# A change to a kernel

A Trainium2 kernel in raw Bass. Each change is traced through the code before it is run; then its result is given, and at the end why.

## The inputs

From the reference program:

~~~python
kernel_name = 'mk_seq_preln_d2_jaxref_r8_2e0dbc'
~~~

The reference program's inputs, by name, type and shape:

~~~text
L0_attn_x: float32 [4, 1024, 128]
L0_attn_Wq: float32 [128, 128]
L0_attn_bq: float32 [128]
L0_attn_Wk: float32 [128, 128]
L0_attn_bk: float32 [128]
L0_attn_Wv: float32 [128, 128]
L0_attn_bv: float32 [128]
L0_attn_Wo: float32 [128, 128]
L0_attn_bo: float32 [128]
L0_ffn_Wr: float32 [128, 8]
L0_ffn_br: float32 [8]
L0_ffn_W1: float32 [8, 128, 128]
L0_ffn_b1: float32 [8, 128]
L0_ffn_W2: float32 [8, 128, 128]
L0_ffn_b2: float32 [8, 128]
L1_attn_Wq: float32 [128, 128]
L1_attn_Wk: float32 [128, 128]
L1_ffn_weight: float32 [128, 128]
L1_ffn_disha: float32 [64, 128]
~~~

## The kernel

This version passes the check below. Parts that the changes do not touch are left out, as marked.

~~~python
from collections import deque
from contextlib import ExitStack
import numpy as np
import concourse.bass as bass
from concourse import mybir
F32 = mybir.dt.float32
BF16 = mybir.dt.bfloat16
U32 = mybir.dt.uint32
ALU = mybir.AluOpType
ACT = mybir.ActivationFunctionType
AX = mybir.AxisListType
P = 128
B, S, D = 4, 1024, 128
H, HD = 16, 8
E, CAP = 8, B * S // 8
TILES = B * S // P
CH = 4
CW = CH * P
CHUNKS = TILES // CH
EPS = 1e-5
GH = 4
NG = B * H // GH
KB = S // P
QC = S // CW
NPROD = 6
Q_PART = (0, 1, 2, 0, 1, 0)
K_PART = (0, 0, 0, 1, 1, 2)
BIASROWS, MAXROWS = 6, 2
AROWS = NPROD * HD + BIASROWS
# ... lines 30 to 36 stand in the diff
    return (np.ascontiguousarray(a, np.float32).view(np.uint32) & np.uint32(0xFFFF0000)).view(np.float32)
def constants():
    pos = np.arange(S) - S // 2
    slopes = np.power(np.float32(2.0 ** (-8.0 / H)), np.arange(1, H + 1, dtype=np.float32)).astype(np.float32)
    s0 = top(slopes)
    s1 = top(slopes - s0)
    s2 = top(slopes - s0 - s1)
    krows = np.ones((BIASROWS + MAXROWS, S), np.float32)
    qrows = np.zeros((2, BIASROWS, GH, QC, 2, CW), np.float32)
# ... lines 46 to 51 left out
    r, k = np.arange(P)[:, None] % 64, np.arange(P)[None, :]
    idm = np.stack([r + 64 * a == k for a in range(2)], 1)
    after = np.stack([np.where(k > r + 64 * a, FILL, 0.0) for a in range(2)], 1)
    ahead = np.stack([np.where(r + 64 * a > k, FILL, 0.0) for a in range(2)], 1)
    at = np.arange(P) % 32
    sel = np.zeros((H, CHUNKS, CHUNKS, P), np.float32)
# ... lines 58 to 64 stand in the diff
        "c_identb": bf16_bits(np.eye(P)),
        "c_masks": bf16_bits(np.stack([idm, after, ahead], 1).reshape(P, 6 * P)),
        "c_ident": np.eye(P, dtype=np.float32),
        "c_sel": sel.reshape(P, CHUNKS * P),
# ... lines 69 to 75 stand in the diff
def attention_units():
    out = []
    for slot, c in enumerate(range(QC - 1, -1, -1)):
        last = CH * (c + 1)
        mixed = [kb for pair in zip(range(last // 2), range(last - 1, last // 2 - 1, -1)) for kb in pair]
        for kb in mixed:
            d = kb - CH * c
            q0 = P * max(d, 0)
            out.append((slot, c, kb, q0, CW - q0, d >= 0))
    return out
def max_units():
    out = []
    for slot, c in enumerate(range(QC - 1, -1, -1)):
        for t in range(CH * c, CH * c + CH):
            for kc in range(c + 1):
                w = min(CW, P * (t + 1) - CW * kc)
                for pairs in ([(0, 1)] if 2 * w <= CW else [(0,), (1,)]):
                    out.append((slot, t, kc, w, pairs))
    return out
UNITS = attention_units()
NU = len(UNITS)
FIRST = [min(u for u in range(NU) if UNITS[u][0] == s) for s in range(QC)]
# ... lines 98 to 100 left out
NM = len(MAXUNITS)
# ... lines 102 to 105 left out
VGROUP = 1
def exp_items(u):
    return [(u, BOTH)] if 2 * UNITS[u][4] <= CW else [(u, PAIR), (u, NEAR), (u, FAR)]
# ... lines 109 to 111 left out
    slot, t, kc, w, pairs = MAXUNITS[k]
# ... lines 113 to 115 left out
def plan():
    SEM, DRAIN, COPY, CUT, HOP, MASK = 60, 170, 260, 500, 2600, 660
# ... lines 118 to 127 left out
    while s_todo or a_todo or v_todo or t_todo:
        ways = []
        if s_todo:
            n, u, heads = s_todo[0]
            g, slot = n * NU + u, UNITS[u][0]
            if (n, slot) in rows_end and (g < NPROBS or g - NPROBS in pv_end):
# ... lines 134 to 143 left out
                banks = range(head, head + len(heads))
                ready = max([ring_free[i] for i in banks] + [rows_end[n, slot] if u in FIRST else 0])
# ... lines 146 to 150 left out
        if v_todo:
            n, u = v_todo[0]
            if (n, u + VGROUP - 1) in probs_done:
                ready = max(probs_done[n, u + i] for i in range(VGROUP))
                if u in FIRST:
                    ready = max(ready, o_end.get(n * QC + UNITS[u][0] - 1, 0))
# ... lines 157 to 162 left out
        if kind == "S":
            n, u, heads = s_todo.popleft()
            g, w = n * NU + u, UNITS[u][4]
            banks = range(head, head + len(heads))
# ... lines 167 to 181 left out
        elif kind == "A":
# ... lines 183 to 193 left out
        elif kind == "V":
# ... lines 195 to 206 left out
        else:
# ... lines 208 to 215 left out
            rows_end[n, slot] = act + HOP
    return order, exps_end, turn_use
ORDER, EXPS_END, TURN = plan()
def build(nc, x, Wq, bq, Wk, bk, Wv, bv, Wo, bo, Wr, br, W1, b1, W2, b2, W1q, W1k, Wf, disha, consts, out):
    ctx = ExitStack()
    with ctx:
        def sb(name, shape, dt=F32):
            return ctx.enter_context(nc.sbuf_tensor(name, shape, dt))
        def sem(name):
            return ctx.enter_context(nc.semaphore(name))
        bank2 = [ctx.enter_context(nc.psum_tensor(f"bank2_{i}", [P, 2 * CW], F32)) for i in range(2)]
        ring = ctx.enter_context(nc.psum_tensor("ring", [P, RING * CW], F32))
        sums = ctx.enter_context(nc.psum_tensor("sums", [P, CW], F32))
        half = [bank2[0][:, 0:CW], bank2[0][:, CW:2 * CW], bank2[1][:, 0:CW], bank2[1][:, CW:2 * CW]]
        b0, b1_, b2_ = (ring[:, CW * i:CW * i + CW] for i in range(RING))
        b3 = sums[:, :]
        q_dram = nc.dram_tensor("q_rows", (NG, 2, 2, NPROD, HD, S), BF16).ap()
# ... lines 233 to 239 stand in the diff
        half_pow = sb("half_pow", [P, TILES // 2])
        wq, wk, wv = sb("wq", [P, D]), sb("wk", [P, D]), sb("wv", [P, D])
        bqc, bkc = sb("bqc", [P, 1]), sb("bkc", [P, 1])
# ... lines 243 to 249 stand in the diff
            w1=sb("w1", [P, E, D]), w2=sb("w2", [P, E, D]), b1c=sb("b1c", [P, E]), b2b=sb("b2b", [P, E, D]),
            w1q=sb("w1q", [P, D]), w1k=sb("w1k", [P, D]), wf=sb("wf", [P, D]), dis=sb("dis", [P, D]))
        ot = sb("sums_in", [P, B, S])
        den = sb("denominators", [P, B, P])
        wts_in, xb_ready, bob_in = sem("wts_in"), sem("xb_ready"), sem("bob_in")
        o_in = [sem(f"o_in{b}") for b in range(B)]
        rden_ready = sem("rden_ready")
        def load_later_weights(queue):
            loads = [(w["wo"][H * d:H * d + H, :], Wo.rearrange("(h d) n -> d h n", d=HD)[d]) for d in range(HD)]
            loads += [(w["wr"][:, :], Wr), (w["brb"][:, :], br.partition_broadcast(P)), (w["rank"][:, :], consts["c_rank"]),
                      (w["sel"][:, :, :].rearrange("p c m -> p (c m)"), consts["c_sel"]),
                      (w["incl"][:, :], consts["c_incl"].bitcast(BF16)), (w["ones"][:, :], consts["c_ones"].bitcast(BF16)),
                      (w["samet"][:, :], consts["c_samet"]),
# ... lines 263 to 266 left out
            loads += [(w["dis"][rd * i:rd * i + rd, :], disha) for i in range(D // rd)]
            for dst, src in loads:
                queue.dma_start(dst, src).then_inc(wts_in, 16)
            queue.dma_start(w["b1c"][:, :], b1.rearrange("e f -> f e"), allow_slow_non_contiguous=True).then_inc(wts_in, 16)
        NLATER = HD + 13 + D // disha.shape[0] + 1
        def load_sums(sp, b):
            groups = slice(b * H // GH, (b + 1) * H // GH)
            sp.dma_start(ot[:, b, :], o_dram[groups, :, 0:HD].rearrange("g i r s -> r (g i) s")).then_inc(o_in[b], 16)
            sp.dma_start(den[:, b, :],
                         o_dram[groups, :, HD].rearrange("g i (j q) -> (g i) j q", q=P)).then_inc(o_in[b], 16)
# ... lines 277 to 283 stand in the diff
        def asb(name, shape, dt=F32):
            return att.enter_context(nc.sbuf_tensor(name, shape, dt))
        NBUF = H // GH
        v_all = asb("v_all", [P, NG, KB, GH, HD + 1])
        q_op = asb("q_operand", [P, NBUF, QC, 2, CW], BF16)
        k_op = asb("k_operand", [P, NBUF, 2, S], BF16)
        parts_out = [sem(f"parts_out{b}") for b in range(B)]
        NSTORE = 2 * 2 * NPROD
        NLOAD = 2 * (QC + 1)
        op_in = [sem(f"op_in{i}") for i in range(NBUF)]
        rows_in = sem("rows_in")
        NCONST = 6
        def load_operands(sp, n):
# ... lines 297 to 299 left out
            for h in range(2):
                rows = slice(64 * h, 64 * h + HD * NPROD)
                for c in range(QC):
                    sp.dma_start(q_op[rows, buf, c, :, :],
                                 q_dram[n, h, :, :, :, CW * c:CW * c + CW].rearrange("j p d s -> (p d) j s")).then_inc(op_in[buf], 16)
                sp.dma_start(k_op[rows, buf, :, :],
                             k_dram[n, h].rearrange("j p d s -> (p d) j s")).then_inc(op_in[buf], 16)
        with att:
            probs = asb("probs", [P, NPROBS, 2, 2, CW])
            xn = ot[:, :, :].rearrange("p b (u d) -> p (b u) d", d=D)
            stats = asb("stats0", [P, B, KB, 6])
            mv = asb("mv0", [P, B, KB, 2])
            ve = asb("ve0", [P, B, KB])
            rs = asb("rs0", [P, B, KB])
            nt = asb("nt0", [P, 2, KB])
            nm = asb("nm0", [P, B, KB])
            full, rest, xt = probs[:, 0], probs[:, 1], probs[:, 2, 0]
            late = (rows[:, :, :].rearrange("p u f -> p (u f)")[:, 0:3 * S].bitcast(BF16)
                    .rearrange("p (z a f) -> p z a f", z=2, a=3))
            parts = [asb(f"qk_parts{b}", [P, 2, 3, S], BF16) for b in range(B - 1)] + [late]
            bsc = asb("bsc", [P, 2])
            norm_in, var_ready, pow_ready, xn_ready = sem("norm_chain"), sem("var_ready"), sem("pow_ready"), sem("xn_ready")
            xt_psum, xt_ready, qk_psum, v_psum = sem("xt_psum"), sem("xt_ready"), sem("qk_psum"), sem("v_psum")
            bias_ready, hi_ready, parts_ready = sem("bias_ready"), sem("hi_ready"), sem("parts_ready")
            mid_ready, v_ready, ones_ready = sem("mid_ready"), sem("v_ready"), sem("ones_ready")
            half_ready = sem("half_ready")
            NW = 4
            NB = 3
            bias_in, xn_by_act, moments_ready = (sem(n) for n in ("bias_in", "xn_by_act", "moments_ready"))
            ON_DVE = KB // CH
# ... lines 330 to 333 left out
            def prepare_sync(sp):
                for b in range(B):
                    sp.dma_start(xn[:, b * KB:(b + 1) * KB, :],
                                 x[b].rearrange("(u p) d -> p u d", p=P)).then_inc(x_in[b], 16)
                sp.dma_start(identb[:, :], consts["c_identb"].bitcast(BF16)).then_inc(const_in, 16)
                sp.dma_start(masks[:, :, :, :].rearrange("p k a q -> p (k a q)"),
                             consts["c_masks"].bitcast(BF16)).then_inc(const_in, 16)
                for h in range(2):
                    sp.dma_start(q_op[64 * h + HD * NPROD:64 * h + AROWS, :, :, :, :].rearrange("r n c p f -> r (n c p f)"),
                                 consts["c_qrows"].bitcast(BF16)[h]).then_inc(const_in, 16)
                    sp.dma_start(k_op[64 * h + HD * NPROD:64 * h + SROWS, :, :, :].rearrange("r n p s -> r (n p) s"),
                                 consts["c_krows"].bitcast(BF16).unsqueeze(1)
                                 .to_broadcast([BIASROWS + MAXROWS, 2 * NBUF, S])).then_inc(const_in, 16)
# ... lines 347 to 351 left out
            def store(sp, k, job):
                b, c = k // QC, k % QC
                to = slice(CW * c, CW * c + CW)
                if job == 0:
                    sp.wait_ge(parts_ready, 2 * (k + 1))
                    sp.wait_ge(mid_ready, 2 * (k + 1))
                    sp.wait_ge(hi_ready, 2 * (k + 1))
                z, p = job // NPROD, job % NPROD
                rows, part = ((q_dram, Q_PART), (k_dram, K_PART))[z]
                sp.dma_start(rows[4 * b:4 * b + 4, :, :, p, :, to].rearrange("g h j d s -> (g h j) d s"),
# ... lines 362 to 368 stand in the diff
            def load_residuals(sp, s):
                if s == 0:
                    sp.wait_ge(parts_out[B - 1], 16 * NSTORE)
                sp.dma_start(rows[:, KB * s:KB * s + KB, X1:X1 + D],
                             x[s].rearrange("(u p) d -> p u d", p=P)).then_inc(xres_in, 16)
            def prepare_gpsimd(pool):
                nc.gpsimd.memset(half_pow[:, :], -0.5).then_inc(half_ready, 1)
                nc.gpsimd.memset(v_all[:, :, :, :, HD:HD + 1], 1.0).then_inc(ones_ready, 1)
                pool.wait_ge(half_ready, 1)
                def power(b):
                    pool.wait_ge(var_ready, b + 1)
                    nc.gpsimd.tensor_tensor(rs[:, b, :], ve[:, b, :], half_pow[:, 0:KB], ALU.pow).then_inc(pow_ready, 1)
                power(0)
                power(1)
                for k in range(CHUNKS):
                    if k % 2 == 0 and k // 2 + 2 < B:
                        power(k // 2 + 2)
                    for z in range(2):
                        pool.wait_ge(mid_ready, 2 * k + z + 1)
                        to = slice(CW * (k % 2), CW * (k % 2) + CW)
                        nc.gpsimd.tensor_tensor(parts[k // 2][:, z, 2, to], rest[:, k % 2, z, :],
                                                parts[k // 2][:, z, 1, to], ALU.subtract).then_inc(parts_ready, 1)
            def prepare_vector(dve):
# ... lines 392 to 396 left out
                def moments(b):
                    dve.wait_ge(x_in[b], 16)
                    for i in range(KB):
                        last = nc.vector.bn_stats(stats[:, b, i, :], xn[:, KB * b + i, :])
                    link(last)
                    for i in range(KB):
# ... lines 403 to 413 left out
                def norm_rows(k):
                    b = k // 2
                    dve.wait_ge(moments_ready, b + 1)
                    for u in range(CH * k, CH * k + CH):
                        last = nc.vector.tensor_scalar(xn[:, u, :], xn[:, u, :], rs[:, b, u % KB:u % KB + 1],
                                                       nm[:, b, u % KB:u % KB + 1], ALU.mult, ALU.add)
# ... lines 420 to 479 left out
            def prepare_scalar(act):
                act.dma_start(ident[:, :], consts["c_ident"]).then_inc(w_in, 16)
# ... lines 482 to 497 left out
                def norm_rows(k):
                    b = k // 2
                    act.wait_ge(moments_ready, b + 1)
                    for u in range(CH * k, CH * k + CH):
                        last = nc.scalar.activation(xn[:, u, :], xn[:, u, :], ACT.Identity,
                                                    bias=nm[:, b, u % KB:u % KB + 1],
                                                    scale=rs[:, b, u % KB:u % KB + 1])
                    last.then_inc(xn_by_act, 1)
                take(0)
                for k in range(CHUNKS):
                    if ON_DVE <= k + 1 + 1 < CHUNKS or k == 0:
                        for kk in range(ON_DVE, 2 + 1) if k == 0 else (k + 1 + 1,):
                            norm_rows(kk)
                    if k + 1 < CHUNKS:
                        take(k + 1)
                    for z, ps in enumerate((psQ, psK)):
# ... lines 514 to 516 left out
                        to = slice(CW * (k % 2), CW * (k % 2) + CW)
# ... lines 518 to 526 left out
            osum = asb("osum", [P, QC, CW])
            m_in = [sem(f"m_in{j}") for j in range(QC)]
            o_out = [sem(f"o_out{j}") for j in range(QC)]
            a_fill, a_read, ring_fill, ring_read = (sem(n) for n in ("a_fill", "a_read", "ring_fill", "ring_read"))
            cut_chain, cut_ready, low_ready = sem("cut_chain"), sem("cut_ready"), sem("low_ready")
            o_clear, masked, pv_done, o_ready = (sem(n) for n in ("o_clear", "masked", "pv_done", "o_ready"))
# ... lines 533 to 538 left out
            def _(sp):
# ... lines 540 to 543 left out
                        for m in range(MAXROWS):
                            r = (h * MAXROWS + m) * 2 * CH
                            dst = q_op[64 * h + AROWS + m:64 * h + AROWS + m + 1, n % NBUF, c, :, :]
                            sp.dma_start(dst.rearrange("o p (t q) -> o (p t) q", q=P),
                                         mrows[r:r + 2 * CH, slot, :]).then_inc(m_in[slot], 16)
                prepare_sync(sp)
# ... lines 550 to 556 stand in the diff
                    if kind == "A" and jobs:
                        store(sp, *jobs.popleft())
                    elif kind == "A" and n >= 5 and args[0] % 8 == 4 and clears:
                        clear_slots(sp, clears.popleft())
                    if kind == "S" and n not in begun:
                        begun.add(n)
                        if 7 <= n < 7 + B:
# ... lines 564 to 572 left out
                    if kind == "O":
# ... lines 574 to 576 left out
                        for i in range(GH):
                            sp.dma_start(o_dram[n, i, :, CW * c:CW * c + CW],
                                         osum[32 * i:32 * i + HD + 1, slot, :]).then_inc(o_out[slot], 16)
                    elif kind == "T":
# ... lines 581 to 583 left out
                load_sums(sp, B - 1)
            @block.tensor
            def _(pe):
                prepare_tensor(pe)
                pe.wait_ge(v_ready, CHUNKS)
                pe.wait_ge(hi_ready, 2 * CHUNKS)
                pe.wait_ge(const_in, 16 * NCONST)
                def max_scores(n, k):
# ... lines 592 to 599 left out
                    if diag:
                        for a in range(2):
                            for h in range(2):
                                rows = slice(64 * h, 64 * h + 64)
                                ends = ps[:, h, 0:w * len(pairs)].rearrange("p (j f) -> p j f", f=w)[:, :, w - P + 64 * a:w]
                                nc.tensor.matmul(ends, masks[rows, 0, a, :],
                                                 masks[rows, 1, a:a + 1, 64 * a:P].to_broadcast([64, len(pairs), P - 64 * a]),
                                                 start=a == 0, stop=False, skip_group_check=True)
                    for j, p in enumerate(pairs):
                        for h in range(2):
                            rows = slice(64 * h, 64 * h + AROWS)
# ... lines 611 to 623 left out
                def scores(n, u, heads, use):
# ... lines 625 to 631 left out
                    for bank, (h, pairs) in enumerate(heads, bank0):
                        rows = slice(64 * h, 64 * h + SROWS)
# ... lines 634 to 645 left out
                def weighted_sums(n, u):
# ... lines 647 to 654 left out
                    for i in range(GH):
                        last = nc.tensor.matmul(psO[32 * i:32 * i + HD + 1, q0:q0 + w], v_all[:, n, kb, i, :],
                                                probs[:, u % NPROBS, i // 2, i % 2, 0:w], start=u in FIRST, stop=u in LAST,
                                                tile_position=(0, 32 * i))
# ... lines 659 to 669 left out
            def _(dve):
                prepare_vector(dve)
                dve.wait_ge(hi_ready, 2 * CHUNKS)
                nc.vector.memset(psO, 0.0).then_inc(o_clear, 1)
                for n in range(NG):
                    if n >= 2:
                        dve.wait_ge(cut_ready, QC * (n - 1))
                    for k, (slot, t, kc, w, pairs) in enumerate(MAXUNITS):
                        dve.wait_ge(a_fill, n * NM + k + 1)
                        src = psA[(n * NM + k) % 2][:, :, 0:w * len(pairs)].rearrange("p h (j f) -> p h j f", f=w)
# ... lines 680 to 685 left out
                for b in range(B - 1):
                    dve.wait_ge(o_in[b], 32)
                    nc.vector.reciprocal(den[:, b, :], den[:, b, :]).then_inc(rden_ready, 1)
            @block.scalar
            def _(act):
                def exps(n, u, heads, use):
# ... lines 692 to 697 left out
                    src = psS[:, bank:bank + len(heads), 0:w * len(pairs)].rearrange("p k (j f) -> p k j f", f=w)
                    dst = probs[:, u % NPROBS, h0:h0 + len(heads), pairs[0]:pairs[-1] + 1, 0:w]
                    nc.scalar.activation(dst, src, ACT.Exp).then_inc(ring_read, 1)
# ... lines 701 to 713 left out
                for kind, n, *args in ORDER:
                    if kind == "S":
                        exps(n, *args)
                    elif kind == "T":
                        maxima_rows(n, *args)
                    elif kind == "O":
                        sums_out(n, *args)
            @block.gpsimd
            def _(pool):
                links = [0]
                def mask(n, u):
                    pool.wait_ge(ring_read, EXPS_END[n, u])
                    tri = probs[:, u % NPROBS, :, :, 0:P].rearrange("p h j q -> p (h j) q")
                    nc.gpsimd.affine_select(out=tri, in_=tri, compare_op=ALU.is_ge, fill=0.0, base=0,
# ... lines 728 to 737 left out
                        first = low_max[:, n % 2, :, :]
                    nc.gpsimd.tensor_copy(hi, first).then_inc(cut_chain, 1)
                    links[0] += 1
                    pool.wait_ge(cut_chain, links[0])
                    nc.gpsimd.tensor_tensor(mid, first, hi, ALU.subtract).then_inc(cut_ready, 1)
                def add_bias(j):
# ... lines 744 to 751 stand in the diff
                prepare_gpsimd(pool)
                biased = 0
                for kind, n, *args in ORDER:
                    if kind == "M" and n >= 12 and biased < CHUNKS:
                        add_bias(biased)
                        biased += 1
                    if kind == "M":
                        mask(n, *args)
                    elif kind == "F":
# ... lines 761 to 775 stand in the diff
        ways = []
        for j, a in enumerate(at):
# ... lines 778 to 784 stand in the diff
                ready = max(ready, done[held[0], j - held[1]] + HOP)
            if a < at[j - 1] or j == 0:
                ways.append((max(ready, free[engine]), -a, j))
        start, _, j = min(ways)
        name, engine, time, _ = STAGES[at[j]]
        free[engine] = done[name, j] = start + time
        order.append((name, j))
        at[j] += 1
# ... lines 793 to 802 stand in the diff
    aqk = sb("aqk", [P, D])
    wft = sb("wft", [P, D])
    at = sb("at", [P, 2, CW])
    xn2 = sb("xn2", [P, TILES, D])
    xt2 = sb("xt2", [P, 2, CW])
    stats2, mv2 = sb("stats2", [P, TILES, 6]), sb("mv2", [P, TILES, 2])
    ve2, rs2, nt2 = sb("ve2", [P, TILES]), sb("rs2", [P, TILES]), sb("nt2", [P, 3, TILES])
    lg, ex, hot = sb("lg", [P, TILES, E]), sb("ex", [P, TILES, E]), sb("hot", [P, TILES, E])
# ... lines 811 to 817 stand in the diff
    ye = sb("ye", [P, E, CH, D])
    x2 = xn2
    stats, mv = sb("stats1", [P, 2, TILES, 6]), sb("mv1", [P, 2, TILES, 2])
    ve, rs, nt = sb("ve1", [P, 2, TILES]), sb("rs1", [P, 2, TILES]), sb("nt1", [P, 2, 2, TILES])
    XE, DEEP = 4, 2
    xe = sb("xe", [P, XE, CH, D + 4])
    xt3, ut = sb("xt3", [P, DEEP, CW]), sb("ut", [P, DEEP, CW])
    th, ee = sb("th", [P, CH, P]), sb("ee", [P, DEEP, CH, P])
    inv = sb("inv", [P, TILES])
    xn4, xt4 = sb("xn4", [P, DEEP, CH, D]), sb("xt4", [P, DEEP, CW])
    res = sb("res", [P, 2, CH, D])
    v_chain = sem("v_chain")
    rb_psum, at_ready, proj_psum, x1_ready, x1_out = (sem(n) for n in ("rb_psum", "at_ready", "proj_psum", "x1_ready", "x1_out"))
    ve2_ready, pw2_ready, scales_ready, xn2_ready = (sem(n) for n in ("ve2_ready", "pw2_ready", "scales_ready", "xn2_ready"))
    t2_psum, xt2_ready, lg_psum, lg_taken, lg_ready, ex_ready = (
# ... lines 833 to 841 stand in the diff
    xe_ready, t3_psum, xt3_ready, u_psum, ut_ready = (sem(n) for n in ("xe_ready", "t3_psum", "xt3_ready", "u_psum", "ut_ready"))
    s_psum, th_ready, ee_ready, em_ready, mix_psum, x3_ready = (sem(n) for n in ("s_psum", "th_ready", "ee_ready", "em_ready", "mix_psum", "x3_ready"))
# ... lines 844 to 850 stand in the diff
    ROUND_AT = [QC * b + QC + 2 for b in range(B)]
    round_of = {u: r for r, (a, z) in enumerate(ROUNDS) for u in range(a, z)}
    TICKS = CHUNKS + 4
    block = ctx.enter_context(nc.Block())
    @block.sync
# ... lines 856 to 873 stand in the diff
                dst = out[b].rearrange("(u t) d -> t u d", t=32)[:, CH * j:CH * j + CH, :]
                sp.dma_start(dst, res[32 * b:32 * b + 32, j % 2, :, :]).then_inc(res_out[j % 2], 16)
        for i in range(2):
            sp.wait_ge(res_out[i], 16 * B * CHUNKS // 2)
    @block.gpsimd
    def _(pool):
        def power(k):
            pool.wait_ge(ve2_ready, k + 1)
            c = slice(CH * k, CH * k + CH)
            nc.gpsimd.tensor_tensor(rs2[:, c], ve2[:, c], half_pow[:, 0:CH], ALU.pow).then_inc(pw2_ready, 1)
        def send_rows(u):
            pool.wait_ge(row_ready, u + 1)
# ... lines 886 to 896 stand in the diff
            ins.then_inc(p_chain, 1)
            pool.wait_ge(p_chain, links[0])
        def scales_of(z, j):
            pool.wait_ge(ve_ready[z], j + 1)
            c = slice(CH * j, CH * j + CH)
            v, r, t = ve[:, z, c], rs[:, z, c], nt[:, z, 0, c]
            link(nc.gpsimd.tensor_tensor(r, v, half_pow[:, 0:CH], ALU.pow))
# ... lines 904 to 906 left out
            link(nc.gpsimd.tensor_tensor(t, t, r, ALU.mult))
            nc.gpsimd.tensor_tensor(nt[:, z, 1, c], mv[:, z, c, 0], t, ALU.mult).then_inc(nt_ready[z], 1)
        def mask(j):
            pool.wait_ge(ee_ready, j + 1)
            nc.gpsimd.tensor_tensor(ee[:, j % DEEP], ee[:, j % DEEP], samet[:, :].unsqueeze(1).to_broadcast([P, CH, P]),
                                    ALU.mult).then_inc(em_ready, 1)
# ... lines 913 to 927 stand in the diff
            elif name == "p1":
                scales_of(1, j)
    @block.vector
    def _(dve):
        chain = [0]
        def link(ins):
# ... lines 934 to 936 left out
        dve.wait_ge(o_in[B - 1], 32)
        nc.vector.reciprocal(den[:, B - 1, :], den[:, B - 1, :]).then_inc(rden_ready, 1)
        def divide(k):
# ... lines 940 to 943 left out
            nc.vector.tensor_tensor(at[:, k % 2, :], ot[:, b, CW * c:CW * c + CW], psRb[k % 2], ALU.mult).then_inc(at_ready, 1)
        def add(k):
            dve.wait_ge(proj_psum, k + 1)
            if k == 0:
                dve.wait_ge(xb_ready, CHUNKS)
            x1 = rows[:, CH * k:CH * k + CH, X1:X1 + D]
            nc.vector.tensor_tensor(x1, x1, psProj[k % 2].rearrange("p (i d) -> p i d", i=CH), ALU.add).then_inc(x1_ready, 1)
            dve.wait_ge(x1_ready, k + 1)
            for u in range(CH * k, CH * k + CH):
                last = nc.vector.bn_stats(stats2[:, u, :], rows[:, u, X1:X1 + D])
# ... lines 954 to 967 left out
        def take_logits(k):
            dve.wait_ge(lg_psum, k + 1)
            if k == 0:
                dve.wait_ge(wts_in, 16 * n_later)
            nc.vector.tensor_tensor(lg[:, CH * k:CH * k + CH, :], psT2[k % 2][:, 0:CH * E].rearrange("p (u e) -> p u e", e=E),
                                    brb[:, :].unsqueeze(1).to_broadcast([P, CH, E]), ALU.add).then_inc(lg_taken, 1)
        def choose(r):
            a, z = ROUNDS[r]
            c, n = slice(a, z), z - a
            wide = lambda v: v.unsqueeze(2).to_broadcast([P, n, E])
            dve.wait_ge(lg_taken, z // CH)
            link(nc.vector.tensor_reduce(col[:, 0, c], lg[:, c, :], AX.X, ALU.max))
            nc.vector.tensor_tensor(lg[:, c, :], lg[:, c, :], wide(col[:, 0, c]), ALU.subtract).then_inc(lg_ready, 1)
            dve.wait_ge(lg_ready, r + 1)
            link(nc.vector.tensor_scalar(hot[:, c, :], lg[:, c, :], 0.0, None, ALU.is_equal))
            link(nc.vector.tensor_tensor(hot[:, c, :], hot[:, c, :], rank[:, :].unsqueeze(1).to_broadcast([P, n, E]), ALU.mult))
            link(nc.vector.tensor_reduce(col[:, 1, c], hot[:, c, :], AX.X, ALU.max))
            link(nc.vector.tensor_tensor(hot[:, c, :], hot[:, c, :], wide(col[:, 1, c]), ALU.is_equal))
            nc.vector.tensor_copy(hotb[:, c, :], hot[:, c, :]).then_inc(hot_ready, 1)
            dve.wait_ge(ex_ready, r + 1)
            link(nc.vector.tensor_reduce(col[:, 2, c], ex[:, c, :], AX.X, ALU.add))
            link(nc.vector.reciprocal(col[:, 3, c], col[:, 2, c]))
        def place(r):
            a, z = ROUNDS[r]
            c, n = slice(a, z), z - a
            dve.wait_ge(pos_psum, r + 1)
            link(nc.vector.tensor_tensor(pos[:, c, :], psPos.rearrange("p (u e) -> p u e", e=E)[:, c, :], hot[:, c, :], ALU.mult))
            link(nc.vector.tensor_reduce(col[:, 4, c], pos[:, c, :], AX.X, ALU.add))
            link(nc.vector.tensor_scalar(col[:, 5, c], col[:, 4, c], float(CAP), None, ALU.is_lt))
            nc.vector.tensor_tensor(gate[:, c], col[:, 5, c], col[:, 3, c], ALU.mult)
            link(nc.vector.tensor_scalar(col[:, 1, c], col[:, 1, c], -float(CAP), float(CAP * E + NOWHERE), ALU.mult, ALU.add))
            link(nc.vector.tensor_tensor(col[:, 4, c], col[:, 4, c], col[:, 1, c], ALU.add))
            link(nc.vector.scalar_tensor_tensor(col[:, 4, c], col[:, 5, c], -float(NOWHERE), col[:, 4, c], ALU.mult, ALU.add))
            nc.vector.tensor_copy(rows[:, c, GATE], gate[:, c])
            nc.vector.tensor_copy(slot[:, c], col[:, 4, c]).then_inc(slot_ready, 1)
        divide(0)
        for t in range(TICKS):
            if t < CHUNKS:
                add(t)
                if t + 1 < CHUNKS:
                    divide(t + 1)
                scales(t)
            if 0 <= t - 3 < CHUNKS:
# ... lines 1011 to 1017 left out
            if t == 1:
                dve.wait_ge(fold_psum, 1)
                nc.vector.tensor_copy(aqk[:, :], psFold[:, 0:P])
                nc.vector.tensor_tensor(wft[:, :], psFold[:, P:2 * P], dis[:, :], ALU.add).then_inc(fold_ready, 1)
        dve.wait_ge(slot_ready, len(ROUNDS))
# ... lines 1023 to 1028 stand in the diff
            nc.vector.tensor_tensor(yb[:, e % 2, :, :], psY[e % 2].rearrange("p (a d) -> p a d", a=CH),
                                    b2b[:, e:e + 1, :].to_broadcast([P, CH, D]), ALU.add).then_inc(yb_ready, 1)
            dve.wait_ge(yb_ready, e + 1)
            for a in range(CH):
                last = nc.vector.scalar_tensor_tensor(ye[:, e, a, :], yb[:, e % 2, a, :], es[:, e, a, GATE:GATE + 1],
                                                      es[:, e, a, X1:X1 + D], ALU.mult, ALU.add)
            last.then_inc(ye_ready, 1)
        def moments(z, j):
            c = range(CH * j, CH * j + CH)
            for u in c:
                last = nc.vector.bn_stats(stats[:, z, u, :], x2[:, u, :])
# ... lines 1040 to 1046 left out
        def mix(j):
            dve.wait_ge(mix_psum, j + 1)
            for k in range(2):
                v = psMix[k].rearrange("p (i c) -> p i c", i=2)
                last = nc.vector.reciprocal(inv[:, CH * j + 2 * k:CH * j + 2 * k + 2], v[:, :, D])
            link(last)
            for i in range(CH):
                u = CH * j + i
                c0 = (i % 2) * (CW // 2)
                last = nc.vector.scalar_tensor_tensor(x2[:, u, :], psMix[i // 2][:, c0:c0 + D], inv[:, u:u + 1],
                                                      x2[:, u, :], ALU.mult, ALU.add)
            last.then_inc(x3_ready, 1)
            dve.wait_ge(x3_ready, j + 1)
            moments(1, j)
        def add_out(j):
            dve.wait_ge(f_psum, j + 1)
            if j >= 2:
                dve.wait_ge(res_out[j % 2], 16 * B * (j // 2))
            nc.vector.tensor_tensor(res[:, j % 2, :, :], x2[:, CH * j:CH * j + CH, :],
# ... lines 1066 to 1072 stand in the diff
            elif name == "add":
                add_out(j)
    @block.tensor
    def _(pe):
        pe.wait_ge(wts_in, 16 * n_later)
        def reciprocals(k):
# ... lines 1079 to 1081 left out
            for i in range(CH):
                last = nc.tensor.matmul(psRb[k % 2][:, P * i:P * i + P], sel[:, CH * c + i, :], den[:, b, :], start=True, stop=True)
# ... lines 1084 to 1091 left out
        def turned(k):
# ... lines 1093 to 1095 left out
            for i in range(CH):
                last = nc.tensor.transpose(psT2[k % 2][:, P * i:P * i + P], xn2[:, CH * k + i, :], ident[:, :])
            last.then_inc(t2_psum, 1)
        def logits(k):
            pe.wait_ge(xt2_ready, k + 1)
            for i in range(CH):
                last = nc.tensor.matmul(psT2[k % 2][:, E * i:E * i + E], xt2[:, k % 2, P * i:P * i + P], wr[:, :], start=True, stop=True)
            last.then_inc(lg_psum, 1)
        def positions(r):
            a, z = ROUNDS[r]
# ... lines 1106 to 1108 left out
            at_cols = lambda u: psPos[:, E * u:E * z]
            nc.tensor.matmul(at_cols(a), incl[:, :], hotb[:, a:z, :].rearrange("p u e -> p (u e)"), start=True, stop=False,
                             skip_group_check=True)
            for u in range(z - 1):
                to = max(u + 1, a)
                last = nc.tensor.matmul(at_cols(to).rearrange("p (u e) -> p u e", e=E), ones[:, :],
                                        hotb[:, u:u + 1, :].to_broadcast([P, z - to, E]), start=False, stop=u == z - 2,
                                        skip_group_check=True)
            last.then_inc(pos_psum, 1)
        nc.tensor.matmul(psFold[:, 0:P], w1q[:, :], w1k[:, :], start=True, stop=True)
        nc.tensor.transpose(psFold[:, P:2 * P], wf[:, :], ident[:, :]).then_inc(fold_psum, 1)
        pe.wait_ge(rden_ready, B)
        reciprocals(0)
        reciprocals(1)
        for t in range(TICKS):
            if t < CHUNKS:
                project(t)
                if t + 2 < CHUNKS:
                    reciprocals(t + 2)
            if 0 <= t - 2 < CHUNKS:
                turned(t - 2)
            if 0 <= t - 3 < CHUNKS:
                logits(t - 3)
# ... lines 1132 to 1137 stand in the diff
                pe.wait_ge(xgt_ready, e - 1)
            for a in range(CH):
                last = nc.tensor.transpose(psG[e % 2][:, P * a:P * a + P], es[:, e, a, XG:XG + D], ident[:, :])
            last.then_inc(g_psum, 1)
        def expert_in(e):
            pe.wait_ge(xgt_ready, e + 1)
            if e >= 2:
                pe.wait_ge(hid_ready, e - 1)
            nc.tensor.matmul(psZ[e % 2], w1[:, e, :], xgt[:, e % 2, :], start=True, stop=True).then_inc(z_psum, 1)
        def expert_out(e):
            pe.wait_ge(hid_ready, e + 1)
            if e >= 2:
                pe.wait_ge(yb_ready, e - 1)
# ... lines 1151 to 1153 left out
            last.then_inc(y_psum, 1)
        columns_of(0)
        for e in range(E + 1):
            if e + 1 < E:
                columns_of(e + 1)
            if e < E:
                expert_in(e)
            if e >= 1:
                expert_out(e - 1)
        def t3(j):
# ... lines 1164 to 1166 left out
            for i in range(CH):
                last = nc.tensor.transpose(psT3[:, P * i:P * i + P], xe[:, j % XE, i, 0:D], ident[:, :])
# ... lines 1169 to 1182 left out
        def mixed(j):
# ... lines 1184 to 1186 left out
            for i in range(CH):
                c0 = (i % 2) * (CW // 2)
                last = nc.tensor.matmul(psMix[i // 2][:, c0:c0 + D + 1], ee[:, j % DEEP, i, :], xe[:, j % XE, i, 0:D + 1],
# ... lines 1190 to 1219 left out
    def _(act):
# ... lines 1221 to 1235 left out
        def gated(r):
            act.wait_ge(slot_ready, r + 1)
            for u in range(*ROUNDS[r]):
                nc.scalar.mul(rows[:, u, XG:XG + D], xn2[:, u, :], gate[:, u:u + 1]).then_inc(row_ready, 1)
# ... lines 1240 to 1250 left out
        act.wait_ge(wts_in, 16 * n_later)
        def columns_of(e):
            act.wait_ge(g_psum, e + 1)
            if e >= 2:
                act.wait_ge(z_psum, e - 1)
            nc.scalar.copy(xgt[:, e % 2, :], psG[e % 2]).then_inc(xgt_ready, 1)
        def hidden(e):
            act.wait_ge(z_psum, e + 1)
            if e >= 2:
                act.wait_ge(y_psum, e - 1)
            nc.scalar.activation(hid[:, e % 2, :], psZ[e % 2], ACT.Relu, bias=b1c[:, e:e + 1]).then_inc(hid_ready, 1)
# ... lines 1262 to 1277 left out
        for name, j in LAST_ORDER:
# ... lines 1279 to 1290 left out
            elif name == "te":
# ... lines 1292 to 1294 left out
                nc.scalar.activation(th[:, :, :].rearrange("p i t -> p (i t)"), psS, ACT.Tanh,
                                     scale=1.0 / float(np.sqrt(np.float32(D)))).then_inc(th_ready, 1)
# ... lines 1297 to 1310 left out
def kernel(**inputs):
# ... lines 1312 to 1314 left out
    arrays, args, consts = {}, [], {}
    for name in _INS:
        a = np.ascontiguousarray(inputs[name])
        arrays[f"in_{name}"] = a
        args.append(nc.dram_tensor(f"in_{name}", a.shape, mybir.dt.from_np(a.dtype), kind="ExternalInput").ap())
    for name, a in constants().items():
        arrays[name] = a
        consts[name] = nc.dram_tensor(name, a.shape, mybir.dt.from_np(a.dtype), kind="ExternalInput").ap()
# ... lines 1323 to 1325 left out
~~~

## The check

Each version is built for the chip and then run in the instruction-level simulator with its race detector on. The run must end, and the outputs must be finite and agree with the reference within bounds. A version can fail by a data race, a semaphore race, a deadlock, NaN or inf, wrong values, a read of memory that it has not written, or a refusal by the build. The simulator fills memory that was never written with NaN and refuses most reads of bytes that still belong to an earlier tile. The race detector takes semaphore waits and drains, with what follows from them, as order. Queue order serves between TensorE's matmuls and transposes, except in the row-tile case below; on another engine it does not order a compute instruction's write after an earlier compute instruction's read, whatever the distance. It also counts as data races, when nothing orders them, two engines on one PSUM bank and 32-partition quadrant, reads included; two matmuls from different row tiles of one tiling mode into one bank and quadrant; and two Pool instructions in which different Q7 cores both read or both write the same 16 partitions, the cores being counted from each operand's start partition. A wait on an engine's compute instruction covers its earlier compute instructions. Most reads of SBUF or PSUM bytes last written under another tensor's name are refused, padding included.

## Change 1, to the kernel above

~~~diff
--- before.py
+++ after.py
@@ -30,7 +30,7 @@
 SROWS = AROWS + MAXROWS
 FILL = -3.0e38
 NOWHERE = 1 << 20
-XG, X1, TOK, GATE, ROW = 0, D, 2 * D, 2 * D + 1, 2 * D + 2
+XG, X1, GATE, ROW = 0, D, 2 * D, 2 * D + 2
 def bf16_bits(a):
     return (np.ascontiguousarray(a, np.float32).view(np.uint32) >> 16).astype(np.uint16)
 def top(a):
@@ -58,7 +58,6 @@
     for j in range(CHUNKS):
         sel[np.arange(P) % H, j, j, np.arange(P)] = 1.0
     fill = np.zeros((P, 2, ROW), np.uint32)
-    fill[:, :, TOK] = NOWHERE
     return {
         "c_qrows": bf16_bits(qrows.reshape(2, BIASROWS, GH * QC * 2 * CW)),
         "c_krows": bf16_bits(krows),
@@ -69,7 +68,6 @@
         "c_incl": bf16_bits(np.arange(P)[:, None] <= np.arange(P)[None, :]),
         "c_ones": bf16_bits(np.ones((P, P))),
         "c_fill": fill.reshape(P, 2 * ROW),
-        "c_tok": (P * np.arange(TILES)[None, :] + np.arange(P)[:, None]).astype(np.uint32),
         "c_samet": (at[:, None] == at[None, :]).astype(np.float32),
         "c_rank": np.tile((E - np.arange(E)).astype(np.float32), (P, 1)),
     }
@@ -233,7 +231,8 @@
         k_dram = nc.dram_tensor("k_rows", (NG, 2, 2, NPROD, HD, S), BF16).ap()
         o_dram = nc.dram_tensor("weighted_sums", (NG, GH, HD + 1, S), F32).ap()
         slots_dram = nc.dram_tensor("expert_rows", (E * CAP, ROW), F32).ap()
-        x2_dram = nc.dram_tensor("x2_rows", (B * S, D), F32).ap()
+        x1_dram = nc.dram_tensor("x1_rows", (B * S, D), F32).ap()
+        y_dram = nc.dram_tensor("expert_out", (E * CAP, D), F32).ap()
         ident = sb("ident", [P, P])
         identb = sb("identb", [P, P], BF16)
         masks = sb("masks", [P, 3, 2, P], BF16)
@@ -243,7 +242,6 @@
         bvb = sb("bvb", [P, D])
         rows = sb("rows", [P, TILES, ROW])
         fill = sb("fill", [P, 2, ROW], U32)
-        tok = sb("tok", [P, TILES], U32)
         w = dict(
             wo=sb("wo", [P, D]), bob=sb("bob", [P, D]), wr=sb("wr", [P, E]), brb=sb("brb", [P, E]), rank=sb("rank", [P, E]),
             sel=sb("sel", [P, CHUNKS, P]), incl=sb("incl", [P, P], BF16), ones=sb("ones", [P, P], BF16), samet=sb("samet", [P, P]),
@@ -277,7 +275,7 @@
         const_in = sem("const_in")
         w_in = sem("w_in")
         x_in = [sem(f"x_in{b}") for b in range(B)]
-        xres_in, fill_in, slots_clear, tok_ready = sem("xres_in"), sem("fill_in"), sem("slots_clear"), sem("tok_ready")
+        xres_in, fill_in, slots_clear = sem("xres_in"), sem("fill_in"), sem("slots_clear")
         scale = 1.0 / float(np.sqrt(np.float32(HD)))
         att = ExitStack()
         ctx.enter_context(att)
@@ -362,7 +360,7 @@
                              parts[b][:, z, part[p], to]).then_inc(parts_out[b], 16)
             def clear_slots(sp, i):
                 if i == 0:
-                    sp.wait_ge(fill_in, 32)
+                    sp.wait_ge(fill_in, 16)
                 n = 2 * P
                 sp.dma_start(slots_dram[n * i:n * i + n, :].rearrange("(p a) f -> p (a f)", a=2),
                              fill[:, :, :].rearrange("p a f -> p (a f)").bitcast(F32)).then_inc(slots_clear, 16)
@@ -550,7 +548,6 @@
                 jobs = deque((k, job) for k in range(QC, CHUNKS) for job in range(2 * NPROD))
                 sp.dma_start(w["bob"][:, :], bo.partition_broadcast(P)).then_inc(bob_in, 16)
                 sp.dma_start(fill[:, :, :].rearrange("p a f -> p (a f)"), consts["c_fill"]).then_inc(fill_in, 16)
-                sp.dma_start(tok[:, :], consts["c_tok"]).then_inc(fill_in, 16)
                 clears = deque(range(E * CAP // (2 * P)))
                 begun = set()
                 for kind, n, *args in ORDER:
@@ -744,8 +741,6 @@
                     if j == 0:
                         pool.wait_ge(xres_in, 16 * B)
                         pool.wait_ge(bob_in, 16)
-                        pool.wait_ge(fill_in, 32)
-                        nc.gpsimd.tensor_copy(rows[:, :, TOK].bitcast(U32), tok[:, :]).then_inc(tok_ready, 1)
                     x1 = rows[:, CH * j:CH * j + CH, X1:X1 + D]
                     nc.gpsimd.tensor_tensor(x1, x1, w["bob"][:, :].unsqueeze(1).to_broadcast([P, CH, D]),
                                             ALU.add).then_inc(xb_ready, 1)
@@ -761,15 +756,15 @@
                         cut_maxima(n, *args)
         later_stages(nc, ctx, sb, sem, w, dict(
             rows=rows, ot=ot, den=den, ident=ident, half_pow=half_pow, banks=half + [b0, b1_, b2_, b3],
-            wts_in=wts_in, o_in=o_in, xb_ready=xb_ready, rden_ready=rden_ready, n_later=NLATER, tok_ready=tok_ready,
-            slots_clear=slots_clear, slots_dram=slots_dram, x2_dram=x2_dram), out)
+            wts_in=wts_in, o_in=o_in, xb_ready=xb_ready, rden_ready=rden_ready, n_later=NLATER,
+            slots_clear=slots_clear, slots_dram=slots_dram, x1_dram=x1_dram, y_dram=y_dram), out)
 def last_plan():
-    STAGES = [("m0", "dve", 2500, None), ("p0", "pool", 2300, None), ("a0", "act", 1800, ("mixed", 4)), ("t3", "pe", 1200, ("x3", 1)),
+    STAGES = [("g", "pool", 5200, None), ("m0", "dve", 2500, None), ("p0", "pool", 2300, None), ("a0", "act", 1800, ("mixed", 4)), ("t3", "pe", 1200, ("x3", 1)),
               ("x3", "act", 650, ("s", 2)), ("u", "pe", 950, ("ut", 1)), ("ut", "act", 650, ("s", 2)), ("s", "pe", 1200, ("te", 1)),
               ("te", "act", 1350, ("mixed", 2)), ("mask", "pool", 1350, None), ("mixed", "pe", 1300, ("mix", 1)),
               ("mix", "dve", 4300, None), ("p1", "pool", 2300, None), ("a1", "act", 1800, ("t4", 2)), ("t4", "pe", 1200, ("x4", 1)),
               ("x4", "act", 650, ("f", 2)), ("f", "pe", 1200, ("add", 1)), ("add", "dve", 750, None)]
-    HOP = 120
+    HOP, LANDING = 120, 2000
     free = dict(dve=0.0, act=0.0, pe=0.0, pool=0.0)
     at, done, order = [0] * CHUNKS, {}, []
     while any(a < len(STAGES) for a in at):
@@ -778,7 +773,7 @@
             if a == len(STAGES):
                 continue
             name, engine, time, held = STAGES[a]
-            ready = done[STAGES[a - 1][0], j] + HOP if a else 0.0
+            ready = done[STAGES[a - 1][0], j] + (LANDING if name == "m0" else HOP) if a else 0.0
             if held and j >= held[1]:
                 if (held[0], j - held[1]) not in done:
                     continue
@@ -793,10 +788,10 @@
     return order
 LAST_ORDER = last_plan()
 def later_stages(nc, ctx, sb, sem, w, shared, out):
-    rows, ot, den, ident, half_pow, banks, slots_dram, x2_dram = (
-        shared[k] for k in ("rows", "ot", "den", "ident", "half_pow", "banks", "slots_dram", "x2_dram"))
-    wts_in, o_in, xb_ready, rden_ready, n_later, tok_ready, slots_clear = (
-        shared[k] for k in ("wts_in", "o_in", "xb_ready", "rden_ready", "n_later", "tok_ready", "slots_clear"))
+    rows, ot, den, ident, half_pow, banks, slots_dram, x1_dram, y_dram = (
+        shared[k] for k in ("rows", "ot", "den", "ident", "half_pow", "banks", "slots_dram", "x1_dram", "y_dram"))
+    wts_in, o_in, xb_ready, rden_ready, n_later, slots_clear = (
+        shared[k] for k in ("wts_in", "o_in", "xb_ready", "rden_ready", "n_later", "slots_clear"))
     wo, wr, brb, rank, sel, incl, ones = (w[k] for k in ("wo", "wr", "brb", "rank", "sel", "incl", "ones"))
     samet, w1, w2, b1c, b2b, w1q, w1k, wf, dis = (
         w[k] for k in ("samet", "w1", "w2", "b1c", "b2b", "w1q", "w1k", "wf", "dis"))
@@ -811,7 +806,7 @@
     hotb = sb("hotb", [P, TILES, E], BF16)
     pos = sb("pos", [P, TILES, E])
     col = sb("col", [P, 6, TILES])
-    gate, slot = sb("gate", [P, TILES]), sb("slot", [P, TILES], U32)
+    gate, slot, back = sb("gate", [P, TILES]), sb("slot", [P, TILES], U32), sb("back", [P, TILES], U32)
     es = rows[:, :, :].rearrange("p (e a) f -> p e a f", a=CH)
     xgt, hid = sb("xgt", [P, 2, CW]), sb("hid", [P, 2, CW])
     yb = sb("yb", [P, 2, CH, D])
@@ -833,9 +828,10 @@
         sem(n) for n in ("t2_psum", "xt2_ready", "lg_psum", "lg_taken", "lg_ready", "ex_ready"))
     hot_ready, pos_psum, slot_ready, row_ready, scattered = (sem(n) for n in ("hot_ready", "pos_psum", "slot_ready", "row_ready", "scattered"))
     es_in = [sem(f"es_in{e}") for e in range(E)]
-    g_psum, xgt_ready, z_psum, hid_ready, y_psum, yb_ready, ye_ready, x2_out = (
-        sem(n) for n in ("g_psum", "xgt_ready", "z_psum", "hid_ready", "y_psum", "yb_ready", "ye_ready", "x2_out"))
+    g_psum, xgt_ready, z_psum, hid_ready, y_psum, yb_ready, ye_ready, y_out = (
+        sem(n) for n in ("g_psum", "xgt_ready", "z_psum", "hid_ready", "y_psum", "yb_ready", "ye_ready", "y_out"))
     x2_in = [sem(f"x2_in{j}") for j in range(CHUNKS)]
+    back_psum, back_ready = sem("back_psum"), sem("back_ready")
     fold_psum, fold_ready = sem("fold_psum"), sem("fold_ready")
     ve_ready, nt_ready = ([sem(f"{n}{i}") for i in range(2)] for n in ("ve_ready", "nt_ready"))
     p_chain = sem("p_chain")
@@ -844,7 +840,7 @@
     xn4_ready, t4_psum, xt4_ready, f_psum, res_ready = (sem(n) for n in ("xn4_ready", "t4_psum", "xt4_ready", "f_psum", "res_ready"))
     res_out = [sem(f"res_out{i}") for i in range(2)]
     psRb, psProj, psT2, psPos = banks[0:2], banks[2:4], banks[4:6], banks[7]
-    psFold = banks[7]
+    psFold, psBack = banks[7], banks[6]
     psG, psZ, psY = banks[0:2], banks[2:4], banks[4:6]
     psT3, psU, psS, psMix, psT4, psOut = banks[0], banks[1], banks[2], banks[3:5], banks[5], banks[6]
     ROUNDS = [(KB * b, KB * b + KB) for b in range(B)]
@@ -856,18 +852,21 @@
     def _(sp):
         for k in range(CHUNKS):
             sp.wait_ge(x1_ready, k + 1)
-            sp.dma_start(x2_dram[CW * k:CW * k + CW, :].rearrange("(u p) d -> p u d", p=P),
+            sp.dma_start(x1_dram[CW * k:CW * k + CW, :].rearrange("(u p) d -> p u d", p=P),
                          rows[:, CH * k:CH * k + CH, X1:X1 + D]).then_inc(x1_out, 16)
+        sp.wait_ge(x1_out, 16 * CHUNKS)
+        for j in range(CHUNKS):
+            sp.wait_ge(row_ready, CH * (j + 1))
+            for b in range(B):
+                src = x1_dram[S * b:S * b + S, :].rearrange("(u t) d -> t u d", t=32)
+                sp.dma_start(x2[32 * b:32 * b + 32, CH * j:CH * j + CH, :], src[:, CH * j:CH * j + CH, :]).then_inc(x2_in[j], 16)
         sp.wait_ge(scattered, 16 * TILES)
-        sp.wait_ge(x1_out, 16 * CHUNKS)
         for e in range(E):
             sp.dma_start(es[:, e, :, :].rearrange("p a f -> p (a f)"),
                          slots_dram[CAP * e:CAP * e + CAP, :].rearrange("(p a) f -> p (a f)", a=CH)).then_inc(es_in[e], 16)
-        sp.wait_ge(x2_out, 16 * E * CH)
-        for j in range(CHUNKS):
-            for b in range(B):
-                src = x2_dram[S * b:S * b + S, :].rearrange("(u t) d -> t u d", t=32)
-                sp.dma_start(x2[32 * b:32 * b + 32, CH * j:CH * j + CH, :], src[:, CH * j:CH * j + CH, :]).then_inc(x2_in[j], 16)
+        for e in range(E):
+            sp.wait_ge(ye_ready, e + 1)
+            sp.dma_start(y_dram[CAP * e:CAP * e + CAP, :].rearrange("(p a) d -> p a d", a=CH), ye[:, e, :, :]).then_inc(y_out, 16)
         for j in range(CHUNKS):
             sp.wait_ge(res_ready, j + 1)
             for b in range(B):
@@ -886,11 +885,16 @@
             nc.gpsimd.indirect_dma_start(
                 out=slots_dram, out_offset=bass.IndirectOffsetOnAxis(ap=slot[:, u:u + 1], axis=0), in_=rows[:, u, :],
                 in_offset=None, bounds_check=E * CAP - 1, oob_is_err=False).then_inc(scattered, 16)
-        def send_tokens(e, a):
-            pool.wait_ge(ye_ready, e + 1)
-            nc.gpsimd.indirect_dma_start(
-                out=x2_dram, out_offset=bass.IndirectOffsetOnAxis(ap=es[:, e, a, TOK:TOK + 1].bitcast(U32), axis=0),
-                in_=ye[:, e, a, :], in_offset=None, bounds_check=B * S - 1, oob_is_err=False).then_inc(x2_out, 16)
+        def fetch(j):
+            if j == 0:
+                pool.wait_ge(back_ready, 1)
+                pool.wait_ge(y_out, 16 * E)
+            pool.wait_ge(x2_in[j], 16 * B)
+            for u in range(CH * j, CH * j + CH):
+                nc.gpsimd.indirect_dma_start(
+                    out=x2[:, u, :], out_offset=None, in_=y_dram,
+                    in_offset=bass.IndirectOffsetOnAxis(ap=back[:, u:u + 1], axis=0),
+                    bounds_check=E * CAP - 1, oob_is_err=False).then_inc(x2_in[j], 16)
         links = [0]
         def link(ins):
             links[0] += 1
@@ -913,15 +917,12 @@
         for k in range(CHUNKS):
             power(k)
         pool.wait_ge(slots_clear, 16 * E * CAP // (2 * P))
-        pool.wait_ge(tok_ready, 1)
         for u in range(TILES):
             send_rows(u)
-        pool.wait_ge(x1_out, 16 * CHUNKS)
-        for e in range(E):
-            for a in range(CH):
-                send_tokens(e, a)
         for name, j in LAST_ORDER:
-            if name == "p0":
+            if name == "g":
+                fetch(j)
+            elif name == "p0":
                 scales_of(0, j)
             elif name == "mask":
                 mask(j)
@@ -1023,6 +1024,8 @@
         dve.wait_ge(row_ready, ROUNDS[-1][0])
         for u in range(*ROUNDS[-1]):
             nc.vector.tensor_scalar(rows[:, u, XG:XG + D], xn2[:, u, :], gate[:, u:u + 1], None, ALU.mult).then_inc(row_ready, 1)
+        dve.wait_ge(back_psum, 1)
+        nc.vector.tensor_copy(back[:, :], psBack[:, 0:TILES]).then_inc(back_ready, 1)
         nc.vector.memset(xe[:, :, :, D:D + 1], 1.0)
         for e in range(E):
             dve.wait_ge(y_psum, e + 1)
@@ -1066,7 +1069,7 @@
                                     psOut.rearrange("p (i d) -> p i d", i=CH), ALU.add).then_inc(res_ready, 1)
         for name, j in LAST_ORDER:
             if name == "m0":
-                dve.wait_ge(x2_in[j], 16 * B)
+                dve.wait_ge(x2_in[j], 16 * (B + CH))
                 moments(0, j)
             elif name == "mix":
                 mix(j)
@@ -1132,6 +1135,13 @@
             for r, at_tick in enumerate(ROUND_AT):
                 if t == at_tick + 1:
                     positions(r)
+        pe.wait_ge(slot_ready, len(ROUNDS))
+        for b in range(B):
+            for q in range(B):
+                last = nc.tensor.matmul(psBack[32 * b:32 * b + 32, 0:TILES].rearrange("p (w q) -> p w q", q=B)[:, :, q],
+                                        ident[:, 32 * q:32 * q + 32], col[:, 4, KB * b:KB * b + KB], start=True, stop=True,
+                                        tile_position=(0, 32 * b))
+        last.then_inc(back_psum, 1)
         def columns_of(e):
             pe.wait_ge(es_in[e], 16)
             if e >= 2:
~~~

### Trace

1. Hunks in order.
- Constants: `TOK` goes, `GATE` moves from 2D+1 = 257 to 2D = 256, and `ROW` stays 258. The fill's TOK value and `c_tok` go.
- DRAM: `x2_dram` becomes `x1_dram`, and `y_dram` is added (4096 x 128).
- SBUF `tok` and semaphore `tok_ready` go, and `fill_in` is awaited at 16.
- `add_bias` loses the copy into `rows[:, :, TOK]`.
- `last_plan` gains stage `g` on pool, with LANDING.
- `back` (U32 [P, 32]), `psBack = banks[6]`, `y_out`, `back_psum` and `back_ready` are added.
- Sync: x1 is stored, x2 is loaded early, then es is loaded and ye is stored to `y_dram`.
- Pool: `send_tokens` becomes `fetch`, a gather into `x2`.
- DVE: `back` is copied from PSUM, and m0 waits for 16 * (B + CH).
- PE: 16 small matmuls go into `psBack`.

2. `fill_in`. One DMA now increments it, so 16 is its full count, and `clear_slots` waits 16. The removed pool wait at 32 guarded only `tok`. The scatters still wait `slots_clear` at 16 * 4096 / 256 = 256. Closed.

3. Who writes each column of `rows` now? XG 0..127 comes from `gated` on ACT for u 0..23 and from the DVE loop for u 24..31. X1 128..255 comes from `load_residuals`, `add_bias` and `add`. Column 256 comes from `nc.vector.tensor_copy(rows[:, c, GATE], gate[:, c])`. Column 257 was GATE before, and no printed line now writes it on its own.

4. Is column 257 read? `send_rows` has `in_=rows[:, u, :]`, which is all 258 words. Does `late` cover the pad? It spans words 0..3071 of the partition. The pad of tile u is word 258u + 257: u = 10 gives 2837, inside, while u = 11 gives 3095, outside. For u = 0..10 the pad holds old bf16 parts written through the same tensor. For u = 11..31 (word 8255 at u = 31) no printed line writes it. `rows` is a `ctx` tensor of its own. The `es` load does cover column 257, but it waits `scattered` at 16 * 32, after all the scatters.

5. The scatter of u = 11 therefore reads 4 bytes per partition that were never written, and that state is NaN. The words travel to column 257 of `slots_dram` and back to `es`. Compute reads only `es` XG, X1 and GATE, so output values would not be touched. The fault is the read itself, on every schedule. A write in an omitted line cannot be excluded, but the passing version needed none, since TOK and GATE filled both columns.

6. PE lines for `psBack`. They wait `slot_ready` at 4. `col[:, 4, c]` is final before `tensor_copy(slot...)`, whose increment follows a link. For b = 1, q = 2 the output is partitions 32..63, columns 2, 6, ..., 30, with K = 128, M = 32, N = 8, and the column tile 32 matches the start partition. Each matmul has `start=True` and nothing accumulates. The Trainium skill's PSUM page says `first_mm` clears bits and not data, so the columns from q = 0 and 1 survive. All 32 columns of all four quadrants are written before DVE reads them.

7. Is the index right? `back[32b+t, 4w+q]` = col4[32q+t, 8b+w], which is token 1024b + 128w + 32q + t. `x2[32b+t, u]` holds token 1024b + 32u + t with u = 4w+q. They are equal. Values stay below 2^21, exact in fp32, and the cast goes into U32.

8. Bank 6 conflicts. In this stage its only other user is `psOut`, written by `f`. The DVE copy of `back` precedes every m0 on DVE, and `f` follows m0 through the stage chain. Reading PSUM on DVE is legal. `back_psum` comes from the last matmul. DVE waits there after its tick loop, which gives `slot_ready` 4, and PE needs nothing later from DVE, so there is no cycle.

9. Early x2 load over `xn2`. Sync waits `row_ready` at 4(j+1): 4 at j = 0, 28 at j = 6, 32 at j = 7. Increments 1..24 are ACT's. DVE starts its eight after `dve.wait_ge(row_ready, ROUNDS[-1][0])` = 24, so a count names its tiles. Is `turned` on PE finished with those tiles? `gated` waits `slot_ready`, which follows `lg_taken` and `lg_psum`, and the transposes precede those on PE. Closed.

10. `x1_dram` is read after `x1_out` 16 * 8 = 128, all eight stores landed. `es` overwrites `rows` only after `x1_out` and `scattered` 512.

11. ye store: it waits `ye_ready` e+1, and each e has its own slice. The `y_dram` row order "(p a)" with a = CH matches `slots_dram`. The gather waits `y_out` at 128, the full count of eight, so no partial count can pass.

12. `x2_in[j]`: four loads give 64. Pool waits 64 and then issues four gathers, reaching 128, which m0 awaits. No gather increment exists before pool's wait, so 64 means all loads landed. A dropped token has an index of at least 2^20, beyond `bounds_check` 4095, and should keep x1. The Trainium skill does not say what a skipped gather row leaves; `oob_is_err=False` suggests a skip. Kept tokens get gate * y + x1 from `ye`.

13. Plan cycle: `g` is stage 0 on pool. Pool, DVE, PE and ACT walk one `LAST_ORDER`, in which a stage is appended only after its predecessor. `fetch` needs only work from before that order starts. Sync's result stores come after its ye stores. No hang.

14. Space: `tok` and `back` are both 32 words, so growth is nil.

15. Weighing. The synchronization, the layout and the new matmuls close. What remains is step 4: from tile 11 on, the scatter reads the pad word at column 257, left without a writer when GATE moved to 256 and ROW stayed 258. It is met on any schedule. The doubt is whether the simulator objects to a pure DMA copy of such bytes whose values are never used. The stated rule fails a read of unwritten memory, so the forecast is that refusal, with a moderate chance of a pass.

Verdict before the run: it reads memory that it has not written, or goes out of bounds (chance of passing: 42 in 100).

### Result

The version read memory that it had not written, or went out of bounds.

~~~text
RuntimeError: Attempt to read data for sbuf tensor rows (id: 16) accessed memory that's partially uninitialized
~~~

## Trying a fix

Steps 3 to 5 found this fault: the message's sbuf tensor `rows`, "partially uninitialized", is the source of `in_=rows[:, u, :]`, whose column 257 has no writer. `ROW` must be 257, so that every column of the scattered row is written and carries data.

~~~diff
--- before.py
+++ after.py
@@ -31,5 +31,5 @@
 FILL = -3.0e38
 NOWHERE = 1 << 20
-XG, X1, GATE, ROW = 0, D, 2 * D, 2 * D + 2
+XG, X1, GATE, ROW = 0, D, 2 * D, 2 * D + 1
 def bf16_bits(a):
     return (np.ascontiguousarray(a, np.float32).view(np.uint32) >> 16).astype(np.uint16)
~~~

With ROW at 257, XG, X1 and GATE fill each row, and `fill`, `c_fill`, `slots_dram` and `es` follow the constant. `rows` shrinks to 8224 words, still above the 3072 of `late`, and each row stays whole fp32 words. The remaining risk lies in what the refusal hid: the gather with skipped indices, the strided `psBack` matmuls, and any left-out line that assumes a width of 258. The trace closes the ordering, so a pass is likely. Chance of passing: 84 in 100.

The patched version stopped with an error in the simulator.

~~~text
RuntimeError: Attempt to update semaphore #196 x2_in0 in software dma but it must start at 0 and instead its value is 64
~~~

### A second try, on top of the first

The first fault is gone: the refusal of `rows` no longer appears, and another fault that it hid now shows. The message says that a software DMA may first update `x2_in0` only while it is 0, and finds 64. The 64 is the four sync loads for j = 0, 16 * B, which `fetch` awaits by `pool.wait_ge(x2_in[j], 16 * B)`. Its gathers, issued by Pool and so software DMAs, then increment the same semaphore. The change set this off by ending the gather with `.then_inc(x2_in[j], 16)`, and all eight `x2_in` share the slip. This repair puts loads and gathers on different semaphores. One new semaphore can count all 32 loads at full total, which needs fewer semaphores than eight for the gathers. `scattered` has only software DMAs, `y_out` only sync stores.

~~~diff
--- before.py
+++ after.py
@@ -832,4 +832,5 @@
         sem(n) for n in ("g_psum", "xgt_ready", "z_psum", "hid_ready", "y_psum", "yb_ready", "ye_ready", "y_out"))
     x2_in = [sem(f"x2_in{j}") for j in range(CHUNKS)]
+    x2_loaded = sem("x2_loaded")
     back_psum, back_ready = sem("back_psum"), sem("back_ready")
     fold_psum, fold_ready = sem("fold_psum"), sem("fold_ready")
@@ -860,5 +861,5 @@
             for b in range(B):
                 src = x1_dram[S * b:S * b + S, :].rearrange("(u t) d -> t u d", t=32)
-                sp.dma_start(x2[32 * b:32 * b + 32, CH * j:CH * j + CH, :], src[:, CH * j:CH * j + CH, :]).then_inc(x2_in[j], 16)
+                sp.dma_start(x2[32 * b:32 * b + 32, CH * j:CH * j + CH, :], src[:, CH * j:CH * j + CH, :]).then_inc(x2_loaded, 16)
         sp.wait_ge(scattered, 16 * TILES)
         for e in range(E):
@@ -890,5 +891,5 @@
                 pool.wait_ge(back_ready, 1)
                 pool.wait_ge(y_out, 16 * E)
-            pool.wait_ge(x2_in[j], 16 * B)
+                pool.wait_ge(x2_loaded, 16 * B * CHUNKS)
             for u in range(CH * j, CH * j + CH):
                 nc.gpsimd.indirect_dma_start(
@@ -1070,5 +1071,5 @@
         for name, j in LAST_ORDER:
             if name == "m0":
-                dve.wait_ge(x2_in[j], 16 * (B + CH))
+                dve.wait_ge(x2_in[j], 16 * CH)
                 moments(0, j)
             elif name == "mix":
~~~

Each `x2_in[j]` now starts at 0 and counts four gathers to 64, the value m0 awaits. `x2_loaded` counts 32 loads to 512, the full total, before any gather is issued, so m0 is ordered after the loads through Pool. Sync issues the loads before its `ye` stores, so the wait adds no cycle. One semaphore is added. What remains is whether skipped gather rows keep x1 and whether the index values in `back` hold; the trace's arithmetic supports the latter. Chance of passing: 84 in 100.

The patched version passed the check.

The patched version passed; it was not run on a chip. The second run no longer refused `rows`. The patch cures both faults: rows have no pad, and each `x2_in` starts at 0 for its gathers. Its wait is wider than the order needs: the gathers of j = 0 now await the loads of every j. Sync issues all of those loads before the `ye` stores, which these gathers await in any case. A gather semaphore per j, with `x2_in` left to the loads, would keep the waits per j. Try 1's "has no writer" is too wide: `late` covers the pads of u = 0..10.

## Why change 1 failed

The rule that decides the first fault is the check's: most reads of memory that the version has not written fail, that of a plain DMA copy included. Before the change the copies into TOK and GATE filled the last two columns of every row.

The second fault has its own rule, given by the simulator's message: a semaphore must be 0 when a software DMA first updates it. The DMA page of the Trainium skill asks for a dedicated semaphore that is 0 at its first DMA use. Sync's loads did find `x2_in0` at 0, so it is the message that turns on the first software DMA. A full count awaited before the gathers makes the order sound, but it does not meet that rule. Before the change sync's loads alone counted on `x2_in`, and Pool's scatters counted on `x2_out`.

On a chip the stray word would only travel to `slots_dram` and back to `es`. The printed compute reads only XG, X1 and GATE there, so for that word only the checker objects.

The trace in hindsight. The forecast was right. Steps 3 to 5 decided the first fault, and their numbers recount correctly. Step 3's assignment of tiles 0..23 to ACT rests on left-out lines that call `gated`. The result settles step 15's doubt: the simulator does refuse a pure DMA read of bytes whose values are never used.

Step 15 also says that the synchronization closes, and the second run contradicts that. Step 12 counts the shared semaphore rightly, to 64 and then 128, but does not ask whether a software DMA may start on one that already stands at 64. Its account of a skipped gather row is a guess from `oob_is_err=False`. The patched version keeps the gather with the same bounds and passed the check; whether the drawn inputs drop a token, and so test a skipped row, is not printed.

To carry over. When a field is dropped from a packed row that DMAs copy whole, check that the row width shrinks with it, or that every remaining column still has a writer before the first whole-row read, tile by tile where an older alias covers only part of the buffer. When a software DMA is added behind other loads, give it a semaphore that is still 0 at its first use, however well the counts work out.
